# Main-loop matmuls of the channel phase rewritten as three float32r products of high and low parts, with new split buffers, handshakes and SBUF layout

A Trainium2 kernel in raw Bass, reviewed for correctness before it was run.

## The reference

~~~python
import numpy as np
import jax
import jax.numpy as jnp
def _softmax(x, axis=-1):
    return jax.nn.softmax(x, axis=axis)
def _gelu(x):
    return jax.nn.gelu(x, approximate=True)
def _silu(x):
    return jax.nn.silu(x)
def _sigmoid(x):
    return jax.nn.sigmoid(x)
def _layernorm(x, axis=-1, eps=1e-05):
    m = jnp.mean(x, axis=axis, keepdims=True)
    v = jnp.var(x, axis=axis, keepdims=True)
    return (x - m) / jnp.sqrt(v + eps)
def _scatter_add(tgt, idx, src, axis=0):
    return tgt.at[idx].add(src)
def _segment_sum(src, seg, n):
    return jax.ops.segment_sum(src, seg, n)
kernel_name = 'mk_cond_resid_d2_seqx_r2_a2378c'
def setup_inputs(seed: int=0):
    np.random.seed(seed)
    _w = jnp.asarray
    def _rec_inputs():
        import jax
        import jax.numpy as jnp
        _rk = jax.random.key(seed)
        x = -7.109e-05 + 0.9999 * jax.random.normal(jax.random.fold_in(_rk, 1), (128, 128, 2048), jnp.float32)
        _lenS = 128 - jax.random.randint(jax.random.fold_in(_rk, 7), (128,), 0, max(1, 128 // 4) + 1, jnp.int32)
        _lenS2 = 128 - jax.random.randint(jax.random.fold_in(_rk, 8), (128,), 0, max(1, 128 // 4) + 1, jnp.int32)
        itok_B_0_15 = jax.random.randint(jax.random.fold_in(_rk, 11), (128,), 0, 16, jnp.int32)
        itok_B_8_3872 = jax.random.randint(jax.random.fold_in(_rk, 12), (128,), 8, 3873, jnp.int32)
        return (x, itok_B_0_15, itok_B_8_3872)
    x, itok_B_0_15, itok_B_8_3872 = _rec_inputs()
    def _L0_cond_setup():
        import jax, jax.numpy as jnp
        import numpy as np
        NUM_CONDITIONS = 16
        IN_CH = 128
        OUT_CH = 128
        B = 64
        T = 2048
        key = jax.random.key(seed)
        k_x, k_w, k_c = jax.random.split(key, 3)
        x = jax.random.normal(k_x, (B, IN_CH, T), dtype=jnp.float32)
        bound = float(np.sqrt(6.0 / IN_CH))
        weights = jax.random.uniform(k_w, (NUM_CONDITIONS, IN_CH, OUT_CH), dtype=jnp.float32, minval=-bound, maxval=bound)
        condition = jax.random.randint(k_c, (B,), 0, NUM_CONDITIONS, dtype=jnp.int64)
        return {'x': x, 'weights': weights, 'condition': condition}
    _L0_cond_all = _L0_cond_setup()
    _L0_cond_in = {k: v for k, v in _L0_cond_all.items() if k in ('weights',)}
    del _L0_cond_all
    def _L1_cond_setup():
        import math
        import jax, jax.numpy as jnp
        import numpy as np
        H, N, B, L = (128, 64, 16, 2048)
        DT_MIN, DT_MAX = (0.001, 0.1)
        def _get_kernel(log_dt, C, log_A_real, A_imag, length):
            Cc = C[..., 0] + 1j * C[..., 1]
            dt = jnp.exp(log_dt)
            A = -jnp.exp(log_A_real) + 1j * A_imag
            dtA = A * dt[:, None]
            P = dtA[:, :, None] * jnp.arange(length, dtype=jnp.float32)
            Cs = Cc * (jnp.exp(dtA) - 1.0) / A
            K = 2.0 * jnp.einsum('hn,hnl->hl', Cs, jnp.exp(P)).real
            return K
        key = jax.random.key(seed)
        ks = jax.random.split(key, 6)
        u = jax.random.normal(ks[0], (B, H, L), dtype=jnp.float32)
        length = jax.random.randint(ks[1], (B,), 0, L)
        log_dt = jax.random.uniform(ks[2], (H,), dtype=jnp.float32) * (math.log(DT_MAX) - math.log(DT_MIN)) + math.log(DT_MIN)
        C = jax.random.normal(ks[3], (H, N, 2), dtype=jnp.float32)
        log_A_real = jnp.log(0.5 * jnp.ones((H, N), dtype=jnp.float32))
        A_imag = math.pi * jnp.broadcast_to(jnp.arange(N, dtype=jnp.float32), (H, N))
        D = jax.random.normal(ks[4], (H,), dtype=jnp.float32)
        return {'u': u, 'length': length, 'log_dt': log_dt, 'C': C, 'log_A_real': log_A_real, 'A_imag': A_imag, 'D': D}
    _L1_cond_all = _L1_cond_setup()
    _L1_cond_in = {k: v for k, v in _L1_cond_all.items() if k in ('log_dt', 'C', 'log_A_real', 'A_imag', 'D')}
    del _L1_cond_all
    return {'x': x, 'itok_B_0_15': itok_B_0_15, 'itok_B_8_3872': itok_B_8_3872, 'L0_cond_weights': _L0_cond_in['weights'], 'L1_cond_log_dt': _L1_cond_in['log_dt'], 'L1_cond_C': _L1_cond_in['C'], 'L1_cond_log_A_real': _L1_cond_in['log_A_real'], 'L1_cond_A_imag': _L1_cond_in['A_imag'], 'L1_cond_D': _L1_cond_in['D']}
def reference(x, itok_B_0_15, itok_B_8_3872, L0_cond_weights, L1_cond_log_dt, L1_cond_C, L1_cond_log_A_real, L1_cond_A_imag, L1_cond_D):
    import jax
    import jax.numpy as jnp
    def _L0_cond_ref(x, weights, condition):
        import jax, jax.numpy as jnp
        import numpy as np
        NUM_CONDITIONS = 16
        IN_CH = 128
        OUT_CH = 128
        B = 64
        T = 2048
        W = weights[condition]
        return jnp.einsum('bct,bcd->bdt', x, W)
    def _L1_cond_ref(u, length, log_dt, C, log_A_real, A_imag, D):
        import math
        import jax, jax.numpy as jnp
        import numpy as np
        H, N, B, L = (128, 64, 16, 2048)
        DT_MIN, DT_MAX = (0.001, 0.1)
        def _get_kernel(log_dt, C, log_A_real, A_imag, length):
            Cc = C[..., 0] + 1j * C[..., 1]
            dt = jnp.exp(log_dt)
            A = -jnp.exp(log_A_real) + 1j * A_imag
            dtA = A * dt[:, None]
            P = dtA[:, :, None] * jnp.arange(length, dtype=jnp.float32)
            Cs = Cc * (jnp.exp(dtA) - 1.0) / A
            K = 2.0 * jnp.einsum('hn,hnl->hl', Cs, jnp.exp(P)).real
            return K
        Bq, Hq, Lq = u.shape
        mask = (jnp.arange(Lq) < length[:, None]).astype(u.dtype)
        u_m = u * mask[:, None, :]
        kernel = _get_kernel(log_dt, C, log_A_real, A_imag, Lq)
        n = 2 * Lq
        k_f = jnp.fft.rfft(kernel, n=n)
        u_f = jnp.fft.rfft(u_m, n=n)
        y = jnp.fft.irfft(u_f * k_f, n=n)[..., :Lq]
        y = y + u_m * D[:, None]
        return y * mask[:, None, :]
    x = x + _L0_cond_ref(x, L0_cond_weights, itok_B_0_15)
    x = x + _L1_cond_ref(x, itok_B_8_3872, L1_cond_log_dt, L1_cond_C, L1_cond_log_A_real, L1_cond_A_imag, L1_cond_D)
    return x
_drawn_inputs = setup_inputs
def setup_inputs(seed=0):
    import zlib
    import numpy as np
    out = dict(_drawn_inputs(seed))
    spreads = {'L1_cond_log_A_real': (-0.6931471824645996, 0.2)}
    factors = {}
    for name, (base, spread) in spreads.items():
        noise = np.random.default_rng([zlib.crc32(name.encode()), seed]).standard_normal(out[name].shape)
        drawn = base * np.exp(spread * noise) if base else spread * noise
        out[name] = jnp.asarray(drawn.astype(out[name].dtype))
    for name, factor in factors.items():
        out[name] = (out[name] * factor).astype(out[name].dtype)
    return out
~~~

## The kernel before

This version passed the check below.

~~~python
import concourse.bass as bass
from concourse import mybir
from contextlib import ExitStack
B, H, T = 128, 128, 2048
P = 128
N = 64
NCOND = 16
CHUNK = 256
NCH = T // CHUNK
NBLK = T // P
BANK = 512
NQ = T // BANK
SLOTS = 4
ROUND = 12582912.0
LOG2E = 1.4426950408889634
LN2 = (0.693359375, -2.12194440e-4)
TWO_PI = (6.28125, 1.9350051879882812e-3, 3.019915981956752e-7)
INV_2PI = 0.15915494309189535
SIN_SCALE = 6.283185
EXP_POLY = [1 / 5040, 1 / 720, 1 / 120, 1 / 24, 1 / 6, 0.5, 1.0, 1.0]
HIGH, LOW = 17, 16
NEXP = HIGH + LOW
NTRIG = 2 * NEXP
COL_P1, COL_P2, COL_Q1, COL_Q2 = 0, HIGH, 2 * HIGH, 2 * HIGH + LOW
COL_S1, COL_S2, COL_CK, COL_RD, COL_RO, COL_DP = range(NTRIG, NTRIG + 6)
NCOL = NTRIG + 6
HS = 32
C_EYE, C_SWAP, C_ONES, C_TAU, C_OFF, C_EXP, C_DELTA = 0, 128, 256, 384, 384 + NTRIG, 384 + 2 * NTRIG, 384 + 2 * NTRIG + NEXP
NCONST = C_DELTA + CHUNK
def s4d_program(nc, x, cond, length, weights, log_dt, c_in, log_a_real, a_imag, d_in, const_in, out):
    fp32, int32, uint8 = mybir.dt.float32, mybir.dt.int32, mybir.dt.uint8
    ALU = mybir.AluOpType
    ACT = mybir.ActivationFunctionType
    x1_dram = nc.dram_tensor("x1_scratch", (B, H, T), fp32, kind="Internal").ap()
    k_dram = [nc.dram_tensor(f"k_scratch{i}", (P, P + CHUNK), fp32, kind="Internal").ap() for i in range(2)]
    ctx = ExitStack()
    with ctx:
        def sb(name, shape, dt=fp32):
            return ctx.enter_context(nc.sbuf_tensor(name, shape, dt))
        def sem(name):
            return ctx.enter_context(nc.semaphore(name))
        tile = [sb(f"tile{i}", [P, T]) for i in range(SLOTS)]
        side = [sb(f"side{i}", [P, T]) for i in range(SLOTS)]
        u_t = [side[i][:, :].rearrange("s (k b) -> s k b", b=B) for i in range(2)]
        w_sel = [sb(f"w_sel{i}", [P, P]) for i in range(SLOTS)]
        const = sb("const", [P, NCONST])
        eye, swap = const[:, C_EYE:C_EYE + P], const[:, C_SWAP:C_SWAP + P]
        ones = const[:, C_ONES:C_ONES + P]
        tau, off = const[:, C_TAU:C_TAU + NTRIG], const[:, C_OFF:C_OFF + NTRIG]
        tau_exp, delta = const[:, C_EXP:C_EXP + NEXP], const[:, C_DELTA:C_DELTA + CHUNK]
        cond_sb = sb("cond_sb", [1, B], int32)
        len_i = sb("len_i", [P, 1], int32)
        len_f = sb("len_f", [P, 1])
        step_i = sb("step_i", [P, T], int32)
        mask = sb("mask", [P, T], uint8)
        table = sb("table", [P, H, NCOL])
        logs = sb("logs", [P, N + 1])
        aim = sb("aim", [P, N])
        c_sb = sb("c_sb", [P, N, 2])
        exps = sb("exps", [P, N + 1])
        base = sb("base", [P, 24, N])
        trig_arg = sb("trig_arg", [P, 2, N])
        trig_out = sb("trig_out", [P, 2, N])
        turned = sb("turned", [P, 5, P])
        ar_t = sb("ar_t", [P, H])
        f_t = sb("f_t", [P, H])
        d_bc = sb("d_bc", [P, H])
        ex = [sb(f"ex{i}", [P, HS * NEXP]) for i in range(5)]
        ex_i = sb("ex_i", [P, HS * NEXP], int32)
        tg = [sb(f"tg{i}", [P, HS, NTRIG]) for i in range(2)]
        par = [sb(f"par{i}", [P, NCOL]) for i in range(2)]
        outer = [sb(f"outer{i}", [P, 2, CHUNK]) for i in range(2)]
        e_mat = [sb(f"e_mat{i}", [P, CHUNK]) for i in range(2)]
        e_rev = [sb(f"e_rev{i}", [P, CHUNK]) for i in range(2)]
        m_tmp = [sb(f"m_tmp{i}", [P, P]) for i in range(2)]
        m_mat = [sb(f"m_mat{i}", [P, P]) for i in range(2)]
        r_tmp = [sb(f"r_tmp{i}", [P, P]) for i in range(2)]
        r_mat = [sb(f"r_mat{i}", [P, P]) for i in range(2)]
        ck_bc = [sb(f"ck_bc{i}", [P, P]) for i in range(2)]
        b_mat = [sb(f"b_mat{i}", [P, 2, P]) for i in range(2)]
        k_pad = [sb(f"k_pad{i}", [P, P + CHUNK]) for i in range(2)]
        toep = [sb(f"toep{i}", [P, CHUNK]) for i in range(2)]
        state = [sb(f"state{i}", [P, P]) for i in range(2)]
        bank = [ctx.enter_context(nc.psum_tensor(f"bank{i}", [P, BANK], fp32)) for i in range(8)]
        y_bank, t_bank, s_bank, b_bank, k_bank = bank[0:2], bank[2:4], bank[4:6], bank[6], bank[7]
        consts_in = sem("consts_in")
        pads_zeroed = sem("pads_zeroed")
        x_loaded = [sem(f"x_loaded{i}") for i in range(SLOTS)]
        w_loaded = [sem(f"w_loaded{i}") for i in range(SLOTS)]
        mixed = [sem(f"mixed{i}") for i in range(SLOTS)]
        x1_stored = [sem(f"x1_stored{i}") for i in range(SLOTS)]
        mm_done = sem("mm_done")
        dve_step = sem("dve_step")
        pool_step = sem("pool_step")
        steps_made = sem("steps_made")
        base_arg = sem("base_arg")
        base_trig = sem("base_trig")
        base_done = sem("base_done")
        turned_done = sem("turned_done")
        turned_kept = sem("turned_kept")
        sin_arg = sem("sin_arg")
        sin_done = sem("sin_done")
        x1_loaded = [sem(f"x1_loaded{i}") for i in range(SLOTS)]
        x2_stored = [sem(f"x2_stored{i}") for i in range(SLOTS)]
        par_ready = sem("par_ready")
        e_ready = sem("e_ready")
        mats_ready = sem("mats_ready")
        b_made = sem("b_made")
        b_ready = sem("b_ready")
        k_made = sem("k_made")
        k_ready = sem("k_ready")
        k_stored = [sem(f"k_stored{i}") for i in range(2)]
        toep_loaded = [sem(f"toep_loaded{i}") for i in range(2)]
        u_made = sem("u_made")
        u_ready = sem("u_ready")
        s_made = sem("s_made")
        s_ready = sem("s_ready")
        y_made = sem("y_made")
        y_seen = sem("y_seen")
        y_taken = sem("y_taken")
        def exp_steps(eng, link, dst, work, work_i):
            v, k, r, p = work
            link(eng.tensor_scalar(v, v, -87.0, 88.0, ALU.max, ALU.min))
            link(eng.tensor_scalar(k, v, LOG2E, ROUND, ALU.mult, ALU.add))
            link(eng.tensor_scalar(k, k, -ROUND, None, ALU.add))
            link(eng.tensor_scalar(r, k, -LN2[0], None, ALU.mult))
            link(eng.tensor_tensor(r, r, v, ALU.add))
            link(eng.tensor_scalar(v, k, -LN2[1], None, ALU.mult))
            link(eng.tensor_tensor(r, r, v, ALU.add))
            link(eng.tensor_scalar(work_i, k, 127.0, float(2 ** 23), ALU.add, ALU.mult))
            link(eng.tensor_scalar(p, r, EXP_POLY[0], EXP_POLY[1], ALU.mult, ALU.add))
            for c in EXP_POLY[2:]:
                link(eng.tensor_tensor(p, p, r, ALU.mult))
                link(eng.tensor_scalar(p, p, c, None, ALU.add))
            link(eng.tensor_tensor(dst, p, work_i.bitcast(fp32), ALU.mult))
        block = ctx.enter_context(nc.Block())
        NSETUP = 7
        @block.sync
        def _(sp):
            for dst, src in ((const[:, :], const_in),
                             (logs[:, 0:N], log_a_real), (logs[:, N:N + 1], log_dt.rearrange("(h a) -> h a", a=1)),
                             (aim[:, :], a_imag), (c_sb[:, :, :], c_in),
                             (len_i[:, :], length.rearrange("(b a) -> b a", a=1)),
                             (cond_sb[:, :], cond.rearrange("(a b) -> a b", a=1))):
                sp.dma_start(dst, src).then_inc(consts_in, 16)
            sp.dma_start(d_bc[:, :], d_in.rearrange("(a h) -> a h", a=1).to_broadcast([P, H])).then_inc(consts_in, 16)
            sp.wait_ge(consts_in, 16 * (NSETUP + 1))
            def load(b, g, j):
                if not (isinstance(g, int) and g == 0):
                    sp.wait_ge(mixed[j], g)
                sp.dma_start(tile[j][:, :], x[bass.ds(b, 1), :, :].rearrange("a c t -> (a c) t")).then_inc(x_loaded[j], 16)
                which = sp.value_load(cond_sb[0:1, bass.ds(b, 1)], min_val=0, max_val=NCOND - 1)
                sp.dma_start(w_sel[j][:, :], weights[bass.ds(which, 1), :, :].rearrange("a c d -> (a c) d")).then_inc(w_loaded[j], 16)
            def store(b, g, j):
                sp.wait_ge(mixed[j], g + 1)
                sp.dma_start(x1_dram[bass.ds(b, 1), :, :].rearrange("a c t -> (a c) t"), side[j][:, :]).then_inc(x1_stored[j], 16)
            def rows(g):
                for j in range(SLOTS):
                    load(g * SLOTS + j, g, j)
                    if j >= 2:
                        store(g * SLOTS + j - 2, g, j - 2)
                    elif not (isinstance(g, int) and g == 0):
                        store(g * SLOTS + j - 2, g - 1, j + 2)
            rows(0)
            with sp.Fori(1, B // SLOTS) as g:
                rows(g)
            for b in (B - 2, B - 1):
                store(b, B // SLOTS - 1, b % SLOTS)
            for j in range(SLOTS):
                sp.wait_ge(x1_stored[j], 16 * (B // SLOTS))
            def load_x1(h, g, j):
                if not (isinstance(g, int) and g == 0):
                    sp.wait_ge(x2_stored[j], 16 * g)
                sp.dma_start(tile[j][:, :], x1_dram[:, bass.ds(h, 1), :].rearrange("b a t -> b (a t)")).then_inc(x1_loaded[j], 16)
            def make_toeplitz(h, i, n):
                sp.wait_ge(k_ready, h + 1)
                sp.wait_ge(toep_loaded[i], 16 * n)
                sp.dma_start(k_dram[i], k_pad[i][:, :]).then_inc(k_stored[i], 16)
                sp.wait_ge(k_stored[i], 16 * (n + 1))
                skewed = bass.AP(tensor=k_dram[i].tensor, offset=k_dram[i].offset + P, ap=[[P + CHUNK - 1, P], [1, CHUNK]])
                sp.dma_start(toep[i][:, :], skewed).then_inc(toep_loaded[i], 16)
            def store_x2(h, g, j):
                sp.wait_ge(y_taken, NQ * (h + 1))
                sp.dma_start(out[:, bass.ds(h, 1), :].rearrange("b a t -> b (a t)"), tile[j][:, :]).then_inc(x2_stored[j], 16)
            sp.wait_ge(pads_zeroed, 2)
            load_x1(0, 0, 0)
            load_x1(1, 0, 1)
            make_toeplitz(0, 0, 0)
            def channels(g, loads, last):
                for j in range(SLOTS):
                    h = g * SLOTS + j
                    if j < 2:
                        load_x1(h + 2, g, j + 2)
                    elif not last:
                        load_x1(h + 2, g + 1, j - 2)
                    if not (last and j == SLOTS - 1):
                        make_toeplitz(h + 1, (j + 1) % 2, g * 2 + (j + 1) // 2)
                    store_x2(h, g, j)
            channels(0, True, False)
            with sp.Fori(1, H // SLOTS - 1) as g:
                channels(g, True, False)
            channels(H // SLOTS - 1, False, True)
            for j in range(SLOTS):
                sp.wait_ge(x2_stored[j], 16 * (H // SLOTS))
        @block.gpsimd
        def _(pool):
            done = [0]
            def link(ins):
                done[0] += 1
                ins.then_inc(pool_step, 1)
                pool.wait_ge(pool_step, done[0])
            for i in range(2):
                pool.memset(k_pad[i][:, 0:P], 0.0).then_inc(pads_zeroed, 1)
            pool.iota(step_i[:, :], [[1, T]], base=0, channel_multiplier=0).then_inc(steps_made, 1)
            pool.wait_ge(turned_kept, 2)
            pool.wait_ge(consts_in, 16 * (NSETUP + 1))
            def bc(ap, k):
                return ap.unsqueeze(2).to_broadcast([P, HS, k])
            for q in range(H // HS):
                hs = slice(q * HS, (q + 1) * HS)
                w, r = tg[0][:, :, :], tg[1][:, :, :]
                link(pool.tensor_tensor(w, bc(f_t[:, hs], NTRIG), tau.unsqueeze(1).to_broadcast([P, HS, NTRIG]), ALU.mult))
                for last in (False, True):
                    link(pool.tensor_scalar(r, w, ROUND, -ROUND, ALU.add, ALU.add))
                    if last:
                        link(pool.tensor_tensor(table[:, hs, 0:NTRIG], w, r, ALU.subtract))
                    else:
                        link(pool.tensor_tensor(w, w, r, ALU.subtract))
                        link(pool.tensor_tensor(w, w, off.unsqueeze(1).to_broadcast([P, HS, NTRIG]), ALU.add))
                pool.sem_inc(sin_arg, 1)
            for q in range(H // HS):
                hs = slice(q * HS, (q + 1) * HS)
                link(pool.tensor_tensor(ex[0][:, :].rearrange("p (h k) -> p h k", k=NEXP), bc(ar_t[:, hs], NEXP),
                                        tau_exp.unsqueeze(1).to_broadcast([P, HS, NEXP]), ALU.mult))
                exp_steps(pool, link, ex[4][:, :], [e[:, :] for e in ex[0:4]], ex_i[:, :])
                e = ex[4][:, :].rearrange("p (h k) -> p h k", k=NEXP)
                if q == 0:
                    pool.wait_ge(sin_done, 1)
                for col, k0, k in ((COL_P1, 0, HIGH), (COL_P2, 0, HIGH), (COL_Q1, HIGH, LOW), (COL_Q2, HIGH, LOW)):
                    link(pool.tensor_tensor(table[:, hs, col:col + k], table[:, hs, col:col + k], e[:, :, k0:k0 + k], ALU.mult))
            re, im, top = slice(0, N), slice(N, P), HIGH - 1
            link(pool.tensor_copy(table[re, :, COL_RD], table[re, :, COL_P1 + top]))
            link(pool.tensor_scalar(table[im, :, COL_RD], table[im, :, COL_P2 + top], -1.0, None, ALU.mult))
            link(pool.tensor_scalar(table[re, :, COL_RO], table[re, :, COL_P2 + top], -1.0, None, ALU.mult))
            link(pool.tensor_copy(table[im, :, COL_RO], table[im, :, COL_P1 + top]))
            link(pool.tensor_scalar(table[:, :, COL_DP], d_bc[:, :], 1.0, None, ALU.add))
            def make_e(h, i, first):
                if not first:
                    pool.wait_ge(y_made, NQ * (h - 1))
                    pool.wait_ge(k_made, h - 1)
                    pool.wait_ge(k_ready, h - 1)
                pool.tensor_copy(par[i][:, :], table[:, bass.ds(h, 1), :].rearrange("p a k -> p (a k)")).then_inc(par_ready, 1)
                pool.wait_ge(par_ready, h + 1)
                for n, (p0, q0) in enumerate(((COL_P1, COL_Q1), (COL_P2, COL_Q2))):
                    pool.tensor_tensor(outer[i][:, n, :].rearrange("p (a b) -> p a b", b=LOW),
                                       par[i][:, p0:p0 + LOW].unsqueeze(2).to_broadcast([P, LOW, LOW]),
                                       par[i][:, q0:q0 + LOW].unsqueeze(1).to_broadcast([P, LOW, LOW]),
                                       ALU.mult).then_inc(e_ready, 1)
                pool.wait_ge(e_ready, h * 4 + 2)
                pool.tensor_tensor(e_mat[i][:, :], outer[i][:, 0, :], outer[i][:, 1, :], ALU.add).then_inc(e_ready, 1)
                pool.tensor_tensor(e_rev[i][:, :], outer[i][:, 0, CHUNK - 1::-1], outer[i][:, 1, CHUNK - 1::-1], ALU.add).then_inc(e_ready, 1)
            for h in range(2):
                make_e(h, h, True)
            with pool.Fori(1, H // 2) as g:
                for i in range(2):
                    make_e(g * 2 + i, i, False)
        @block.scalar
        def _(act):
            act.wait_ge(base_arg, 1)
            nc.scalar.activation(trig_out[:, :, :], trig_arg[:, :, :], ACT.Sin, scale=SIN_SCALE).then_inc(base_trig, 1)
            act.wait_ge(turned_done, 5)
            for n, dst in enumerate((ar_t[:, :], f_t[:, :], table[:, :, COL_S1], table[:, :, COL_S2])):
                last = nc.scalar.activation(dst, bank[0][:, n * P:(n + 1) * P], ACT.Copy)
            last.then_inc(turned_kept, 1)
            nc.scalar.activation(table[:, :, COL_CK], bank[1][:, 0:P], ACT.Copy).then_inc(turned_kept, 1)
            act.wait_ge(sin_arg, H // HS)
            nc.scalar.activation(table[:, :, 0:NTRIG], table[:, :, 0:NTRIG], ACT.Sin, scale=SIN_SCALE).then_inc(sin_done, 1)
            def keep_b(h, i):
                act.wait_ge(b_made, h + 1)
                nc.scalar.activation(b_mat[i][:, :, :], b_bank[:, 0:2 * P].rearrange("p (a n) -> p a n", a=2), ACT.Copy).then_inc(b_ready, 1)
            def keep_u(h, i, q):
                act.wait_ge(u_made, h * NQ + (q + 1))
                nc.scalar.activation(side[i][:, q * BANK:(q + 1) * BANK], t_bank[q % 2][:, :], ACT.Copy).then_inc(u_ready, 1)
            def keep_s(h, c):
                act.wait_ge(s_made, h * (NCH - 1) + c)
                nc.scalar.activation(state[c % 2][:, :], s_bank[(c - 1) // 4][:, ((c - 1) % 4) * P:((c - 1) % 4 + 1) * P], ACT.Copy).then_inc(s_ready, 1)
            def channel(h, i, last):
                keep_s(h, 1)
                for c in range(1, NCH):
                    if c < NCH - 1:
                        keep_s(h, c + 1)
                    if not last:
                        if c % 2:
                            keep_u(h + 1, 1 - i, c // 2)
                        if c == 4:
                            keep_b(h + 1, 1 - i)
            for q in range(NQ):
                keep_u(0, 0, q)
            keep_b(0, 0)
            with act.Fori(0, H // 2 - 1) as g:
                for i in range(2):
                    channel(g * 2 + i, i, False)
            channel(H - 2, 0, False)
            channel(H - 1, 1, True)
        @block.vector
        def _(dve):
            done = [0]
            def link(ins):
                done[0] += 1
                ins.then_inc(dve_step, 1)
                dve.wait_ge(dve_step, done[0])
            v = nc.vector
            dve.wait_ge(consts_in, 16 * (NSETUP + 1))
            link(v.tensor_copy(len_f[:, :], len_i[:, :]))
            (are, ar, ai, k, r, t, er, xr, xi, nr, den, rd, qr, qi, c2r, c2i, lr, li, w0, w1, w2) = (base[:, n, :] for n in range(21))
            e5 = [e[:, 0:N + 1] for e in ex]
            link(v.tensor_copy(e5[0], logs[:, :]))
            exp_steps(v, link, exps[:, :], e5[0:4], ex_i[:, 0:N + 1])
            dt = exps[:, N:N + 1]
            link(v.tensor_scalar(are, exps[:, 0:N], -1.0, None, ALU.mult))
            link(v.tensor_scalar(ar, are, dt, None, ALU.mult))
            link(v.tensor_scalar(ai, aim[:, :], dt, None, ALU.mult))
            link(v.tensor_scalar(k, ai, INV_2PI, ROUND, ALU.mult, ALU.add))
            link(v.tensor_scalar(k, k, -ROUND, None, ALU.add))
            link(v.tensor_copy(r, ai))
            for part in TWO_PI:
                link(v.scalar_tensor_tensor(r, k, -part, r, ALU.mult, ALU.add))
            link(v.tensor_scalar(trig_arg[:, 0, :], r, INV_2PI, None, ALU.mult))
            link(v.tensor_scalar(w0, trig_arg[:, 0, :], 0.25, None, ALU.add))
            link(v.tensor_scalar(w1, w0, ROUND, -ROUND, ALU.add, ALU.add))
            v.tensor_tensor(trig_arg[:, 1, :], w0, w1, ALU.subtract).then_inc(base_arg, 1)
            e4 = [e[:, 0:N] for e in ex]
            link(v.tensor_copy(e4[0], ar))
            exp_steps(v, link, er, e4[0:4], ex_i[:, 0:N])
            dve.wait_ge(base_trig, 1)
            link(v.tensor_tensor(xr, er, trig_out[:, 1, :], ALU.mult))
            link(v.tensor_tensor(xi, er, trig_out[:, 0, :], ALU.mult))
            link(v.tensor_scalar(nr, xr, -1.0, None, ALU.add))
            link(v.tensor_tensor(w0, are, are, ALU.mult))
            link(v.tensor_tensor(w1, aim[:, :], aim[:, :], ALU.mult))
            link(v.tensor_tensor(den, w0, w1, ALU.add))
            link(v.reciprocal(rd, den))
            def complex_mult(o_re, o_im, a_re, a_im, b_re, b_im, conj=False):
                link(v.tensor_tensor(w0, a_re, b_re, ALU.mult))
                link(v.tensor_tensor(w1, a_im, b_im, ALU.mult))
                link(v.tensor_tensor(o_re, w0, w1, ALU.add if conj else ALU.subtract))
                link(v.tensor_tensor(w0, a_im, b_re, ALU.mult))
                link(v.tensor_tensor(w1, a_re, b_im, ALU.mult))
                link(v.tensor_tensor(o_im, w0, w1, ALU.subtract if conj else ALU.add))
            complex_mult(qr, qi, nr, xi, are, aim[:, :], conj=True)
            link(v.tensor_tensor(qr, qr, rd, ALU.mult))
            link(v.tensor_tensor(qi, qi, rd, ALU.mult))
            complex_mult(c2r, c2i, c_sb[:, :, 0], c_sb[:, :, 1], qr, qi)
            link(v.tensor_scalar(c2r, c2r, 2.0, None, ALU.mult))
            link(v.tensor_scalar(c2i, c2i, 2.0, None, ALU.mult))
            complex_mult(lr, li, c2r, c2i, xr, xi)
            for n, (one, two) in enumerate(((ar, ar), (trig_arg[:, 0, :], trig_arg[:, 0, :]), (lr, lr), (li, li), (c2r, c2i))):
                link(v.tensor_copy(turned[:, n, 0:N], one))
                if n == 2:
                    link(v.tensor_scalar(turned[:, n, N:P], two, -1.0, None, ALU.mult))
                elif n < 4:
                    link(v.tensor_copy(turned[:, n, N:P], two))
                else:
                    v.tensor_copy(turned[:, n, N:P], two).then_inc(base_done, 1)
            dve.wait_ge(steps_made, 1)
            link(v.tensor_scalar(mask[:, :], step_i[:, :], len_f[:, 0:1], None, ALU.is_lt))
            def mix(b, g, j):
                if not (isinstance(g, int) and g == 0):
                    dve.wait_ge(x1_stored[j], g * 16)
                dve.wait_ge(mm_done, b + 1)
                for q in range(NQ):
                    cols = slice(q * BANK, (q + 1) * BANK)
                    last = v.tensor_tensor(side[j][:, cols], bank[(j % 2) * NQ + q][:, :], tile[j][:, cols], ALU.add)
                last.then_inc(mixed[j], 1)
            for j in range(SLOTS):
                mix(j, 0, j)
            with dve.Fori(1, B // SLOTS) as g:
                for j in range(SLOTS):
                    mix(g * SLOTS + j, g, j)
            def mats(h, i):
                dve.wait_ge(par_ready, h + 1)
                if not (isinstance(h, int) and h < 2):
                    dve.wait_ge(y_made, NQ * (h - 1))
                p = par[i]
                v.tensor_scalar(m_tmp[i][:, :], eye, p[:, COL_S1:COL_S1 + 1], None, ALU.mult).then_inc(mats_ready, 1)
                v.tensor_scalar(r_tmp[i][:, :], eye, p[:, COL_RD:COL_RD + 1], None, ALU.mult).then_inc(mats_ready, 1)
                v.tensor_scalar(ck_bc[i][:, :], ones, p[:, COL_CK:COL_CK + 1], None, ALU.mult).then_inc(mats_ready, 1)
                dve.wait_ge(mats_ready, h * 5 + 3)
                v.scalar_tensor_tensor(m_mat[i][:, :], swap, p[:, COL_S2:COL_S2 + 1], m_tmp[i][:, :], ALU.mult, ALU.add).then_inc(mats_ready, 1)
                v.scalar_tensor_tensor(r_mat[i][:, :], swap, p[:, COL_RO:COL_RO + 1], r_tmp[i][:, :], ALU.mult, ALU.add).then_inc(mats_ready, 1)
            def keep_k(h, i, n):
                dve.wait_ge(k_made, h + 1)
                dve.wait_ge(k_stored[i], 16 * n)
                v.scalar_tensor_tensor(k_pad[i][:, P:P + CHUNK], delta, par[i][:, COL_DP:COL_DP + 1], k_bank[:, 0:CHUNK],
                                       ALU.mult, ALU.add).then_inc(k_ready, 1)
            def channel(h, i, j, n, last):
                if not last:
                    mats(h + 1, 1 - i)
                for q in range(NQ):
                    dve.wait_ge(y_made, h * NQ + (q + 1))
                    dve.sem_inc(y_seen, 1)
                    cols = slice(q * BANK, (q + 1) * BANK)
                    v.copy_predicated(tile[j][:, cols], mask[:, cols], y_bank[q % 2][:, :]).then_inc(y_taken, 1)
                    if q == 1 and not last:
                        keep_k(h + 1, 1 - i, n)
            dve.wait_ge(pads_zeroed, 2)
            mats(0, 0)
            keep_k(0, 0, 0)
            def channels(g, last):
                for j in range(SLOTS):
                    channel(g * SLOTS + j, j % 2, j, g * 2 + (j + 1) // 2, last and j == SLOTS - 1)
            channels(0, False)
            with dve.Fori(1, H // SLOTS - 1) as g:
                channels(g, False)
            channels(H // SLOTS - 1, True)
        @block.tensor
        def _(pe):
            mm = nc.tensor.matmul
            pe.wait_ge(consts_in, 16 * (NSETUP + 1))
            pe.wait_ge(base_done, 1)
            for n in range(5):
                nc.tensor.transpose(bank[n // 4][:, (n % 4) * P:(n % 4 + 1) * P], turned[:, n, :], eye).then_inc(turned_done, 1)
            pe.wait_ge(turned_kept, 2)
            def products(b, g, j):
                pe.wait_ge(x_loaded[j], (g + 1) * 16)
                pe.wait_ge(w_loaded[j], (g + 1) * 16)
                if not (isinstance(g, int) and g == 0 and j < 2):
                    pe.wait_ge(mixed[(j + 2) % SLOTS], g + 1 if j >= 2 else g)
                for q in range(NQ):
                    last = mm(bank[(j % 2) * NQ + q][:, :], w_sel[j][:, :], tile[j][:, q * BANK:(q + 1) * BANK], start=True, stop=True)
                last.then_inc(mm_done, 1)
            for j in range(SLOTS):
                products(j, 0, j)
            with pe.Fori(1, B // SLOTS) as g:
                for j in range(SLOTS):
                    products(g * SLOTS + j, g, j)
            for j in range(SLOTS):
                pe.wait_ge(mixed[j], B // SLOTS)
            def turn(h, j, k):
                q = k // 4
                if k % 4 == 0 and not (isinstance(h, int) and h == 0 and q < 2):
                    pe.wait_ge(u_ready, h * NQ + (q - 1))
                ins = nc.tensor.transpose(t_bank[q % 2][:, (k % 4) * P:(k % 4 + 1) * P], tile[j][:, k * P:(k + 1) * P], eye)
                if k % 4 == 3:
                    ins.then_inc(u_made, 1)
            def make_mats(h, i):
                pe.wait_ge(e_ready, h * 4 + 4)
                pe.wait_ge(mats_ready, h * 5 + 5)
                if not (isinstance(h, int) and h == 0):
                    pe.wait_ge(b_ready, h)
                    pe.wait_ge(k_ready, h)
                mm(k_bank[:, 0:CHUNK], ck_bc[i][:, :], e_mat[i][:, :], start=True, stop=True).then_inc(k_made, 1)
                for p in range(2):
                    ins = mm(b_bank[:, p * P:(p + 1) * P], e_rev[i][:, p * P:(p + 1) * P], m_mat[i][:, :], start=True, stop=True)
                ins.then_inc(b_made, 1)
            def drive(h, i, half):
                c0, n = (0, 4) if half == 0 else (4, NCH - 5)
                u = u_t[i].rearrange("s (c p) b -> s c p b", p=2)
                for p in range(2):
                    ins = mm(s_bank[half][:, 0:n * P], b_mat[i][:, p, :], u[:, c0:c0 + n, p, :], start=(p == 0), stop=(p == 1), skip_group_check=True)
                if half == 0:
                    ins.then_inc(s_made, 1)
            def channel(h, i, j, n, g, last):
                pe.wait_ge(b_ready, h + 1)
                pe.wait_ge(u_ready, h * NQ + NQ)
                drive(h, i, 0)
                if not last:
                    jn, gn = (j + 1) % SLOTS, g + (j + 1) // SLOTS
                    pe.wait_ge(x1_loaded[jn], (gn + 1) * 16)
                pe.wait_ge(toep_loaded[i], (n + 1) * 16)
                for c in range(NCH):
                    y = y_bank[(c // 2) % 2]
                    y0 = (c % 2) * CHUNK
                    if c >= 1:
                        pe.wait_ge(s_ready, h * (NCH - 1) + c)
                    if 1 <= c < NCH - 1:
                        at = (c % 4) * P
                        mm(s_bank[c // 4][:, at:at + P], r_mat[i][:, :], state[c % 2][:, :], start=False, stop=True, skip_group_check=True).then_inc(s_made, 1)
                    if c % 2 == 0 and not (isinstance(h, int) and h == 0 and c < 4):
                        pe.wait_ge(y_taken, h * NQ + (c // 2 - 1))
                    ins = mm(y[:, y0:y0 + CHUNK], u_t[i][:, 2 * c, :], toep[i][:, :], start=(c % 2 == 0), stop=False, skip_group_check=True)
                    ins = mm(y[:, y0 + P:y0 + CHUNK], u_t[i][:, 2 * c + 1, :], toep[i][:, 0:P], start=False, stop=(c == 0), skip_group_check=True)
                    if c >= 1:
                        ins = mm(y[:, y0:y0 + CHUNK], state[c % 2][:, :], e_mat[i][:, :], start=False, stop=True, skip_group_check=True)
                    if c % 2:
                        ins.then_inc(y_made, 1)
                    if c == 2:
                        drive(h, i, 1)
                    if not last:
                        turn(h + 1, jn, 2 * c)
                        turn(h + 1, jn, 2 * c + 1)
                        if c == 3:
                            make_mats(h + 1, 1 - i)
            pe.wait_ge(x1_loaded[0], 16)
            for k in range(NBLK):
                turn(0, 0, k)
            make_mats(0, 0)
            def channels(g, last):
                for j in range(SLOTS):
                    channel(g * SLOTS + j, j % 2, j, g * 2 + j // 2, g, last and j == SLOTS - 1)
            channels(0, False)
            with pe.Fori(1, H // SLOTS - 1) as g:
                channels(g, False)
            channels(H // SLOTS - 1, True)
_INS = ["x", "itok_B_0_15", "itok_B_8_3872", "L0_cond_weights", "L1_cond_log_dt", "L1_cond_C",
        "L1_cond_log_A_real", "L1_cond_A_imag", "L1_cond_D"]
def _constants(np):
    c = np.zeros((P, NCONST), np.float32)
    rows = np.arange(P)
    c[rows, C_EYE + rows] = 1.0
    c[rows, C_SWAP + (rows + N) % P] = 1.0
    c[:, C_ONES:C_ONES + P] = 1.0
    high, low = 16.0 * np.arange(HIGH), np.arange(LOW)
    c[:, C_TAU:C_TAU + NTRIG] = np.concatenate([high, high, low, low])
    imag = (rows >= N)[:, None] * 0.25
    o = np.concatenate([np.full(HIGH, 0.25), np.full(HIGH, 0.5), np.full(LOW, 0.25), np.zeros(LOW)])
    c[:, C_OFF:C_OFF + NTRIG] = o + imag * (np.arange(NTRIG) < 2 * HIGH)
    c[:, C_EXP:C_EXP + NEXP] = np.concatenate([high, low])
    c[:, C_DELTA] = 1.0
    return c
def kernel(**inputs):
    import numpy as np
    import concourse.bacc as bacc
    from concourse.bass_utils import run_bass_kernel_spmd
    nc = bacc.Bacc("TRN2", target_bir_lowering=False, num_devices=1)
    arrays, args = {}, []
    for name, a in [(n, np.ascontiguousarray(inputs[n])) for n in _INS] + [("constants", _constants(np))]:
        arrays[f"in_{name}"] = a
        args.append(nc.dram_tensor(f"in_{name}", a.shape, mybir.dt.from_np(a.dtype), kind="ExternalInput").ap())
    out = nc.dram_tensor("out_0", (B, H, T), mybir.dt.float32, kind="ExternalOutput").ap()
    s4d_program(nc, *args[:9], args[9], out)
    r = run_bass_kernel_spmd(nc, [arrays], core_ids=[0])
    return r.results[0]["out_0"]
~~~

## The change

The change replaces the large fp32 matmuls of the state-space phase (input to state, Toeplitz, state to output) with three float32r matmuls over a rounded high part and a residual low part, keeping near-fp32 accuracy at lower TensorE cost. ScalarE or GpSimd writes most high parts, VectorE or GpSimd subtracts to get the low parts, and new semaphores (`u_half`, `b_half`, `s_half`, `s_split`, `toep_split`) carry the handshakes. The state-to-output product runs one chunk later so that the split is off the critical path, and state buffers go to three slots. Space comes from `HS = 16` and from placing `step_i` in `side[0]`.

~~~diff
--- before.py
+++ after.py
@@ -23,13 +23,13 @@
 NTRIG = 2 * NEXP
 COL_P1, COL_P2, COL_Q1, COL_Q2 = 0, HIGH, 2 * HIGH, 2 * HIGH + LOW
 COL_S1, COL_S2, COL_CK, COL_RD, COL_RO, COL_DP = range(NTRIG, NTRIG + 6)
 NCOL = NTRIG + 6
-HS = 32
+HS = 16
 C_EYE, C_SWAP, C_ONES, C_TAU, C_OFF, C_EXP, C_DELTA = 0, 128, 256, 384, 384 + NTRIG, 384 + 2 * NTRIG, 384 + 2 * NTRIG + NEXP
 NCONST = C_DELTA + CHUNK
 def s4d_program(nc, x, cond, length, weights, log_dt, c_in, log_a_real, a_imag, d_in, const_in, out):
-    fp32, int32, uint8 = mybir.dt.float32, mybir.dt.int32, mybir.dt.uint8
+    fp32, fp32r, int32, uint8 = mybir.dt.float32, mybir.dt.float32r, mybir.dt.int32, mybir.dt.uint8
     ALU = mybir.AluOpType
     ACT = mybir.ActivationFunctionType
     x1_dram = nc.dram_tensor("x1_scratch", (B, H, T), fp32, kind="Internal").ap()
     k_dram = [nc.dram_tensor(f"k_scratch{i}", (P, P + CHUNK), fp32, kind="Internal").ap() for i in range(2)]
@@ -40,9 +40,11 @@
         def sem(name):
             return ctx.enter_context(nc.semaphore(name))
         tile = [sb(f"tile{i}", [P, T]) for i in range(SLOTS)]
         side = [sb(f"side{i}", [P, T]) for i in range(SLOTS)]
-        u_t = [side[i][:, :].rearrange("s (k b) -> s k b", b=B) for i in range(2)]
+        u_hi = [sb(f"u_hi{i}", [P, NBLK, B], fp32r) for i in range(2)]
+        u_lo = [sb(f"u_lo{i}", [P, NBLK, B], fp32r) for i in range(2)]
+        u_odd = [side[i][:, 0:T // 2].rearrange("s (c b) -> s c b", b=B) for i in range(2)]
         w_sel = [sb(f"w_sel{i}", [P, P]) for i in range(SLOTS)]
         const = sb("const", [P, NCONST])
         eye, swap = const[:, C_EYE:C_EYE + P], const[:, C_SWAP:C_SWAP + P]
         ones = const[:, C_ONES:C_ONES + P]
@@ -50,9 +52,9 @@
         tau_exp, delta = const[:, C_EXP:C_EXP + NEXP], const[:, C_DELTA:C_DELTA + CHUNK]
         cond_sb = sb("cond_sb", [1, B], int32)
         len_i = sb("len_i", [P, 1], int32)
         len_f = sb("len_f", [P, 1])
-        step_i = sb("step_i", [P, T], int32)
+        step_i = side[0].bitcast(int32)
         mask = sb("mask", [P, T], uint8)
         table = sb("table", [P, H, NCOL])
         logs = sb("logs", [P, N + 1])
         aim = sb("aim", [P, N])
@@ -76,12 +78,19 @@
         m_mat = [sb(f"m_mat{i}", [P, P]) for i in range(2)]
         r_tmp = [sb(f"r_tmp{i}", [P, P]) for i in range(2)]
         r_mat = [sb(f"r_mat{i}", [P, P]) for i in range(2)]
         ck_bc = [sb(f"ck_bc{i}", [P, P]) for i in range(2)]
-        b_mat = [sb(f"b_mat{i}", [P, 2, P]) for i in range(2)]
+        e_hi = [sb(f"e_hi{i}", [P, CHUNK], fp32r) for i in range(2)]
+        e_lo = [sb(f"e_lo{i}", [P, CHUNK], fp32r) for i in range(2)]
+        b_hi = [sb(f"b_hi{i}", [P, 2, P], fp32r) for i in range(2)]
+        b_lo = [sb(f"b_lo{i}", [P, 2, P], fp32r) for i in range(2)]
+        t_hi = [sb(f"t_hi{i}", [P, CHUNK], fp32r) for i in range(2)]
+        t_lo = [sb(f"t_lo{i}", [P, CHUNK], fp32r) for i in range(2)]
         k_pad = [sb(f"k_pad{i}", [P, P + CHUNK]) for i in range(2)]
         toep = [sb(f"toep{i}", [P, CHUNK]) for i in range(2)]
-        state = [sb(f"state{i}", [P, P]) for i in range(2)]
+        state = [sb(f"state{i}", [P, P]) for i in range(3)]
+        s_hi = [sb(f"s_hi{i}", [P, P], fp32r) for i in range(3)]
+        s_lo = [sb(f"s_lo{i}", [P, P], fp32r) for i in range(3)]
         bank = [ctx.enter_context(nc.psum_tensor(f"bank{i}", [P, BANK], fp32)) for i in range(8)]
         y_bank, t_bank, s_bank, b_bank, k_bank = bank[0:2], bank[2:4], bank[4:6], bank[6], bank[7]
         consts_in = sem("consts_in")
         pads_zeroed = sem("pads_zeroed")
@@ -105,17 +114,22 @@
         par_ready = sem("par_ready")
         e_ready = sem("e_ready")
         mats_ready = sem("mats_ready")
         b_made = sem("b_made")
+        b_half = sem("b_half")
         b_ready = sem("b_ready")
         k_made = sem("k_made")
         k_ready = sem("k_ready")
         k_stored = [sem(f"k_stored{i}") for i in range(2)]
         toep_loaded = [sem(f"toep_loaded{i}") for i in range(2)]
         u_made = sem("u_made")
+        u_half = sem("u_half")
         u_ready = sem("u_ready")
         s_made = sem("s_made")
         s_ready = sem("s_ready")
+        s_half = sem("s_half")
+        s_split = sem("s_split")
+        toep_split = sem("toep_split")
         y_made = sem("y_made")
         y_seen = sem("y_seen")
         y_taken = sem("y_taken")
         def exp_steps(eng, link, dst, work, work_i):
@@ -255,11 +269,14 @@
                     pool.tensor_tensor(outer[i][:, n, :].rearrange("p (a b) -> p a b", b=LOW),
                                        par[i][:, p0:p0 + LOW].unsqueeze(2).to_broadcast([P, LOW, LOW]),
                                        par[i][:, q0:q0 + LOW].unsqueeze(1).to_broadcast([P, LOW, LOW]),
                                        ALU.mult).then_inc(e_ready, 1)
-                pool.wait_ge(e_ready, h * 4 + 2)
+                pool.wait_ge(e_ready, h * 6 + 2)
                 pool.tensor_tensor(e_mat[i][:, :], outer[i][:, 0, :], outer[i][:, 1, :], ALU.add).then_inc(e_ready, 1)
+                pool.tensor_tensor(e_hi[i][:, :], outer[i][:, 0, :], outer[i][:, 1, :], ALU.add).then_inc(e_ready, 1)
                 pool.tensor_tensor(e_rev[i][:, :], outer[i][:, 0, CHUNK - 1::-1], outer[i][:, 1, CHUNK - 1::-1], ALU.add).then_inc(e_ready, 1)
+                pool.wait_ge(e_ready, h * 6 + 4)
+                pool.tensor_tensor(e_lo[i][:, :], e_mat[i][:, :], e_hi[i][:, :].bitcast(fp32), ALU.subtract).then_inc(e_ready, 1)
             for h in range(2):
                 make_e(h, h, True)
             with pool.Fori(1, H // 2) as g:
                 for i in range(2):
@@ -276,24 +293,29 @@
             act.wait_ge(sin_arg, H // HS)
             nc.scalar.activation(table[:, :, 0:NTRIG], table[:, :, 0:NTRIG], ACT.Sin, scale=SIN_SCALE).then_inc(sin_done, 1)
             def keep_b(h, i):
                 act.wait_ge(b_made, h + 1)
-                nc.scalar.activation(b_mat[i][:, :, :], b_bank[:, 0:2 * P].rearrange("p (a n) -> p a n", a=2), ACT.Copy).then_inc(b_ready, 1)
+                nc.scalar.activation(b_hi[i][:, :, :], b_bank[:, 0:2 * P].rearrange("p (a n) -> p a n", a=2), ACT.Copy).then_inc(b_half, 1)
             def keep_u(h, i, q):
                 act.wait_ge(u_made, h * NQ + (q + 1))
-                nc.scalar.activation(side[i][:, q * BANK:(q + 1) * BANK], t_bank[q % 2][:, :], ACT.Copy).then_inc(u_ready, 1)
+                blocks = t_bank[q % 2][:, :].rearrange("s (k b) -> s k b", b=B)
+                nc.scalar.activation(u_odd[i][:, 2 * q:2 * q + 2, :], blocks[:, 1::2, :], ACT.Copy)
+                nc.scalar.activation(u_hi[i][:, 4 * q:4 * q + 4, :], blocks, ACT.Copy).then_inc(u_half, 1)
             def keep_s(h, c):
                 act.wait_ge(s_made, h * (NCH - 1) + c)
-                nc.scalar.activation(state[c % 2][:, :], s_bank[(c - 1) // 4][:, ((c - 1) % 4) * P:((c - 1) % 4 + 1) * P], ACT.Copy).then_inc(s_ready, 1)
+                now = s_bank[(c - 1) // 4][:, ((c - 1) % 4) * P:((c - 1) % 4 + 1) * P]
+                nc.scalar.activation(state[c % 3][:, :], now, ACT.Copy).then_inc(s_ready, 1)
+                act.wait_ge(s_ready, h * (NCH - 1) + c)
+                nc.scalar.activation(s_hi[c % 3][:, :], state[c % 3][:, :], ACT.Copy).then_inc(s_half, 1)
             def channel(h, i, last):
                 keep_s(h, 1)
                 for c in range(1, NCH):
                     if c < NCH - 1:
                         keep_s(h, c + 1)
                     if not last:
                         if c % 2:
                             keep_u(h + 1, 1 - i, c // 2)
-                        if c == 4:
+                        if c == 3:
                             keep_b(h + 1, 1 - i)
             for q in range(NQ):
                 keep_u(0, 0, q)
             keep_b(0, 0)
@@ -392,21 +414,54 @@
                 dve.wait_ge(k_made, h + 1)
                 dve.wait_ge(k_stored[i], 16 * n)
                 v.scalar_tensor_tensor(k_pad[i][:, P:P + CHUNK], delta, par[i][:, COL_DP:COL_DP + 1], k_bank[:, 0:CHUNK],
                                        ALU.mult, ALU.add).then_inc(k_ready, 1)
+            def split_b(h, i):
+                dve.wait_ge(b_half, h + 1)
+                v.tensor_tensor(b_lo[i][:, :, :], b_bank[:, 0:2 * P].rearrange("p (a n) -> p a n", a=2),
+                                b_hi[i][:, :, :].bitcast(fp32), ALU.subtract).then_inc(b_ready, 1)
+            def split_u(h, i, q):
+                dve.wait_ge(u_half, h * NQ + (q + 1))
+                v.tensor_tensor(u_lo[i][:, 4 * q:4 * q + 4, :], t_bank[q % 2][:, :].rearrange("s (k b) -> s k b", b=B),
+                                u_hi[i][:, 4 * q:4 * q + 4, :].bitcast(fp32), ALU.subtract).then_inc(u_ready, 1)
+            def split_s(h, c):
+                dve.wait_ge(s_half, h * (NCH - 1) + c)
+                v.tensor_tensor(s_lo[c % 3][:, :], state[c % 3][:, :], s_hi[c % 3][:, :].bitcast(fp32), ALU.subtract).then_inc(s_split, 1)
+            def split_toeplitz(h, i, n):
+                dve.wait_ge(toep_loaded[i], (n + 1) * 16)
+                v.tensor_copy(t_hi[i][:, :], toep[i][:, :]).then_inc(toep_split, 1)
+                dve.wait_ge(toep_split, h * 2 + 1)
+                v.tensor_tensor(t_lo[i][:, :], toep[i][:, :], t_hi[i][:, :].bitcast(fp32), ALU.subtract).then_inc(toep_split, 1)
+            def take_y(h, j, q):
+                dve.wait_ge(y_made, h * NQ + (q + 1))
+                dve.sem_inc(y_seen, 1)
+                cols = slice(q * BANK, (q + 1) * BANK)
+                v.copy_predicated(tile[j][:, cols], mask[:, cols], y_bank[q % 2][:, :]).then_inc(y_taken, 1)
             def channel(h, i, j, n, last):
                 if not last:
                     mats(h + 1, 1 - i)
-                for q in range(NQ):
-                    dve.wait_ge(y_made, h * NQ + (q + 1))
-                    dve.sem_inc(y_seen, 1)
-                    cols = slice(q * BANK, (q + 1) * BANK)
-                    v.copy_predicated(tile[j][:, cols], mask[:, cols], y_bank[q % 2][:, :]).then_inc(y_taken, 1)
-                    if q == 1 and not last:
+                split_s(h, 1)
+                for c in range(1, NCH):
+                    if c < NCH - 1:
+                        split_s(h, c + 1)
+                    if c % 2 == 0:
+                        take_y(h, j, c // 2 - 1)
+                    elif not last and c < NCH - 1:
+                        split_u(h + 1, 1 - i, c // 2)
+                    if not last and c == 3:
                         keep_k(h + 1, 1 - i, n)
+                        split_b(h + 1, 1 - i)
+                take_y(h, j, NQ - 1)
+                if not last:
+                    split_u(h + 1, 1 - i, NQ - 1)
+                    split_toeplitz(h + 1, 1 - i, n)
             dve.wait_ge(pads_zeroed, 2)
             mats(0, 0)
+            for q in range(NQ):
+                split_u(0, 0, q)
             keep_k(0, 0, 0)
+            split_b(0, 0)
+            split_toeplitz(0, 0, 0)
             def channels(g, last):
                 for j in range(SLOTS):
                     channel(g * SLOTS + j, j % 2, j, g * 2 + (j + 1) // 2, last and j == SLOTS - 1)
             channels(0, False)
@@ -443,48 +498,61 @@
                 ins = nc.tensor.transpose(t_bank[q % 2][:, (k % 4) * P:(k % 4 + 1) * P], tile[j][:, k * P:(k + 1) * P], eye)
                 if k % 4 == 3:
                     ins.then_inc(u_made, 1)
             def make_mats(h, i):
-                pe.wait_ge(e_ready, h * 4 + 4)
+                pe.wait_ge(e_ready, h * 6 + 6)
                 pe.wait_ge(mats_ready, h * 5 + 5)
                 if not (isinstance(h, int) and h == 0):
                     pe.wait_ge(b_ready, h)
                     pe.wait_ge(k_ready, h)
                 mm(k_bank[:, 0:CHUNK], ck_bc[i][:, :], e_mat[i][:, :], start=True, stop=True).then_inc(k_made, 1)
                 for p in range(2):
                     ins = mm(b_bank[:, p * P:(p + 1) * P], e_rev[i][:, p * P:(p + 1) * P], m_mat[i][:, :], start=True, stop=True)
                 ins.then_inc(b_made, 1)
+            def split_mm(to, w_hi, w_lo, m_hi, m_lo, start, stop):
+                mm(to, w_hi, m_hi, start=start, stop=False, skip_group_check=True)
+                mm(to, w_hi, m_lo, start=False, stop=False, skip_group_check=True)
+                return mm(to, w_lo, m_hi, start=False, stop=stop, skip_group_check=True)
             def drive(h, i, half):
+                pe.wait_ge(u_ready, h * NQ + (2 * half + 2))
                 c0, n = (0, 4) if half == 0 else (4, NCH - 5)
-                u = u_t[i].rearrange("s (c p) b -> s c p b", p=2)
+                u = [a[i][:, :, :].rearrange("s (c p) b -> s c p b", p=2)[:, c0:c0 + n, :, :] for a in (u_hi, u_lo)]
                 for p in range(2):
-                    ins = mm(s_bank[half][:, 0:n * P], b_mat[i][:, p, :], u[:, c0:c0 + n, p, :], start=(p == 0), stop=(p == 1), skip_group_check=True)
+                    ins = split_mm(s_bank[half][:, 0:n * P], b_hi[i][:, p, :], b_lo[i][:, p, :], u[0][:, :, p, :], u[1][:, :, p, :],
+                                   start=(p == 0), stop=(p == 1))
                 if half == 0:
                     ins.then_inc(s_made, 1)
             def channel(h, i, j, n, g, last):
+                def place(c):
+                    return y_bank[(c // 2) % 2], (c % 2) * CHUNK
+                def from_state(c):
+                    y, y0 = place(c)
+                    pe.wait_ge(s_split, h * (NCH - 1) + c)
+                    ins = split_mm(y[:, y0:y0 + CHUNK], s_hi[c % 3][:, :], s_lo[c % 3][:, :], e_hi[i][:, :], e_lo[i][:, :], start=False, stop=True)
+                    if c % 2:
+                        ins.then_inc(y_made, 1)
                 pe.wait_ge(b_ready, h + 1)
-                pe.wait_ge(u_ready, h * NQ + NQ)
                 drive(h, i, 0)
                 if not last:
                     jn, gn = (j + 1) % SLOTS, g + (j + 1) // SLOTS
                     pe.wait_ge(x1_loaded[jn], (gn + 1) * 16)
-                pe.wait_ge(toep_loaded[i], (n + 1) * 16)
+                pe.wait_ge(toep_split, h * 2 + 2)
                 for c in range(NCH):
-                    y = y_bank[(c // 2) % 2]
-                    y0 = (c % 2) * CHUNK
-                    if c >= 1:
-                        pe.wait_ge(s_ready, h * (NCH - 1) + c)
                     if 1 <= c < NCH - 1:
                         at = (c % 4) * P
-                        mm(s_bank[c // 4][:, at:at + P], r_mat[i][:, :], state[c % 2][:, :], start=False, stop=True, skip_group_check=True).then_inc(s_made, 1)
+                        pe.wait_ge(s_ready, h * (NCH - 1) + c)
+                        mm(s_bank[c // 4][:, at:at + P], r_mat[i][:, :], state[c % 3][:, :], start=False, stop=True, skip_group_check=True).then_inc(s_made, 1)
                     if c % 2 == 0 and not (isinstance(h, int) and h == 0 and c < 4):
                         pe.wait_ge(y_taken, h * NQ + (c // 2 - 1))
-                    ins = mm(y[:, y0:y0 + CHUNK], u_t[i][:, 2 * c, :], toep[i][:, :], start=(c % 2 == 0), stop=False, skip_group_check=True)
-                    ins = mm(y[:, y0 + P:y0 + CHUNK], u_t[i][:, 2 * c + 1, :], toep[i][:, 0:P], start=False, stop=(c == 0), skip_group_check=True)
-                    if c >= 1:
-                        ins = mm(y[:, y0:y0 + CHUNK], state[c % 2][:, :], e_mat[i][:, :], start=False, stop=True, skip_group_check=True)
-                    if c % 2:
-                        ins.then_inc(y_made, 1)
+                    if c % 2 == 0 and c > 0:
+                        pe.wait_ge(u_ready, h * NQ + (c // 2 + 1))
+                    y, y0 = place(c)
+                    split_mm(y[:, y0:y0 + CHUNK], u_hi[i][:, 2 * c, :], u_lo[i][:, 2 * c, :], t_hi[i][:, :], t_lo[i][:, :], start=(c % 2 == 0), stop=False)
+                    mm(y[:, y0 + P:y0 + CHUNK], u_odd[i][:, c, :], toep[i][:, 0:P], start=False, stop=(c == 0), skip_group_check=True)
+                    if c >= 2:
+                        from_state(c - 1)
+                    if c == NCH - 1:
+                        from_state(c)
                     if c == 2:
                         drive(h, i, 1)
                     if not last:
                         turn(h + 1, jn, 2 * c)
~~~

## The check

The check is the build for the chip, then a run in the instruction-level simulator with its race detector on. The run must end, and the outputs must be finite and agree with the reference within bounds. The ways it can end:

A. it passes
B. a data race: two accesses to the same memory (SBUF, PSUM or DRAM) that nothing orders, a PSUM bank conflict among them
C. a semaphore race: a wait that different increments can meet, or an increment or clear that is not ordered with a wait and can change what the wait sees
D. deadlock or hang: instructions wait on each other for ever, whether the build finds the cycle, the simulator stops, or the run times out
E. NaN or inf turns up in an output or on the way
F. wrong values: finite, but they differ from the reference by more than the check allows
G. a read of memory that was never written or still holds another tile's data, or an access out of bounds
H. the build refuses the kernel: no space, an operand or instruction that the hardware rules do not allow, or a check of the builder such as low-precision accumulation
I. the chip stops the program with an error

## The review, before the run

**SBUF space.** This is the tightest place.
- Summing every `sb(...)` per partition gives 212,580 bytes. The largest items are `tile` and `side` at 65,536, `u_hi` and `u_lo` at 32,768, and `table` at 36,864.
- The Trainium skill's SBUF page leaves about 208 KiB after the descriptor scratch. Spare space is about 250 bytes.
- Rounding each tensor up to 32 bytes costs 124 more (`const`, `len_i`, `len_f`, `logs`, `exps`). It still fits, unless the builder reserves a few hundred bytes.

**`step_i = side[0].bitcast(int32)`.** The iota writes it and `steps_made` orders the mask read. The mask op is linked, so VectorE waits for it before `mix` writes `side[0]`. The bitcast is on the handle rather than on a slice, which is a small build risk.

**State slots.** Chunks 1..7 use slots 1,2,0,1,2,0,1.
- `keep_s(c+3)` needs the `s_made` from iteration c+2. By then PE has passed `from_state(c)` in iteration c+1, which waited for `s_split` c. Every reader of the slot is finished.
- Chunk 7 and the next channel's chunk 1 share slot 1. The next `drive(…, 0)` follows `from_state(7)` in PE order and raises the `s_made` that ScalarE waits for. Safe.

**y banks.**
- `from_state(c)` runs in iteration c+1, after that chunk's Toeplitz products. For odd c the new `start=True` is in the other bank. For even c the same bank is touched, but with `start=False`.
- The start at even c clears the bank's bits, so the odd half first overwrites and then accumulates.
- `y_made` rises at c=1,3,5,7, four per channel. Bank reuse waits for `y_taken` at `h*NQ + (c//2 - 1)`, which is the take two quarters earlier.

**t, b and s banks.**
- ScalarE reads `t_bank` twice and raises `u_half`; VectorE reads it next and raises `u_ready`. PE waits for `u_ready` before rewriting the bank, so no two engines share a bank at once. `b_bank` follows the same chain through `b_half` and `b_ready`.
- `s_bank` is rewritten only after `s_ready`. The `s_hi` copy reads SBUF.

**Double-buffered operands.**
- `e_hi` and `e_lo` are rewritten after `y_made` reaches `NQ*(h-1)`, which covers channel h-2's last product.
- `u_hi`, `u_lo`, `u_odd`, `b_hi` and `b_lo` are rewritten behind PE's `u_made` or `b_made` from the following channel.
- `toep` is reloaded after a `k_ready` that follows channel h-2 on PE.
- The `t_hi`/`t_lo` rewrite follows VectorE's own wait on `y_made`.

**Counts.**
- `e_ready` has six increments: two outer, `e_mat`, `e_hi`, `e_rev`, `e_lo`. The waits are +2, +4 and +6. At +4 `e_rev` may still be running, but all increments come in order from one engine.
- `toep_split` has two per channel, with waits +1 and +2. `s_made`, `s_ready`, `s_half` and `s_split` have seven each.
- `sin_arg` rises eight times and its wait is `H // HS`.
- `drive` half 0 reads blocks 0–7 and waits for two quarters; half 1 reads 8–13 and waits for four. Chunk c waits for quarter c//2.

**Deadlock.** One full channel was traced across PE, ScalarE, VectorE and SP.
- PE iteration 3 makes `k_made` and `b_made`. ScalarE and VectorE ask for them at their c=3, after `keep_s(4)`/`split_s(4)`, whose `s_made` PE raises at the start of iteration 3.
- `keep_b` moved from 4 to 3, so `split_b` does not stall ahead of `take_y`.
- The final `split_toeplitz` needs SP's `make_toeplitz(h+1)`, which needs only `k_ready` from c=3 and older stores.
- The prologue and the `last` branches also close.

**Shapes and operand rules.**
- `u_odd` receives blocks 4q+1 and 4q+3 at indices 2q and 2q+1, as its reader expects.
- Each fp32r matmul has both operands fp32r, with 256, 384 or 512 even columns. The 128-column product stays fp32 on both sides.
- Each VectorE subtraction has at most one PSUM input, as the Trainium skill's PSUM page requires.

**Numerics.** High parts are rounded on write and residuals use the rounded bits through `.bitcast(fp32)`. Only low×low is dropped. The recurrence stays fp32. No new read precedes its write.

**Least trust:** the build, for the SBUF margin, the handle bitcast and fp32r outputs on GpSimd.

A 72%, B 5%, C 2%, D 3%, E 1%, F 4%, G 1%, H 11%, I 1%.

Forecast: A

## The result

The version passed the check.

## Which parts matter

Each of these was run through the same check:

- the change without its part at lines 396 to 447 (from `def channel(h, i, j, n, last):`) of the kernel before: deadlocked ("DeadlockException: Deadlock detected! / simulate(): machine quiescent with 26 timeline(s) still parked — deadlock: /   core 0 I-1035: parked on SemWait { wait: SyncWait { sync_type: semaphore, id: 157, ant_name: Some("y_made"), wait_mode: sem_ge_reg, wait_value: None, wait_reg: Some("Pool_tmp_1031") }, receive_overhead_ns: 8 }")

## Why

The orders below are read from the code. The passing run confirms them together, not one by one.

**The VectorE split calls.** These calls are now the only source of `u_ready`, `b_ready`, `s_split` and `toep_split`. The part left out starts at VectorE's `def channel(h, i, j, n, last):` and takes every split with it. It ends at line 447, so it also puts PE's `e_ready` wait in `make_mats` back to `h * 4 + 4`; PE stops before it reaches that wait. That version deadlocked.

- PE's prologue runs `turn(0, 0, k)` for all 16 blocks, then `make_mats(0, 0)`, then the channels. At k = 8, `pe.wait_ge(u_ready, h * NQ + (q - 1))` asks for 1, and without `split_u` nothing raises it.
- GpSimd finishes `make_e` for h = 0 and 1. At h = 2 it reaches `pool.wait_ge(y_made, NQ * (h - 1))`, which asks for 4.
- The increments of `y_made` lie in PE's channels, after the wait where PE stands. So GpSimd waits for PE, and PE waits for the absent VectorE increment.

The message shows only the GpSimd wait on `y_made`, with its value in a register. PE's place is read from the code.

In the full change the VectorE prologue calls `split_u(0, 0, q)` four times and only then `keep_k(0, 0, 0)`. With `keep_k` first, VectorE would wait for `k_made`, which PE raises after the turns, while PE waits at k = 8 (not run).

**Three state slots.** For c up to 6, `from_state(c)` now runs one iteration late, in c+1; `from_state(7)` still runs in iteration 7. `keep_s(c+3)` reuses slot c % 3 and waits for the `s_made` raised in iteration c+2, so PE has already issued `from_state(c)`. That call waited for `s_split`, so VectorE's read is finished too. With two slots, `keep_s(c+2)` would wait for the `s_made` at the top of iteration c+1, which stands before `from_state(c)`. The overwrite would then be unordered with that read (not run).

**y banks.** `start=(c % 2 == 0)` is true only for an even chunk, and it reaches only that chunk's first product. The late `from_state` adds with `start=False`. For even c it shares a bank with the odd chunk's products, which also do not start. For odd c the new start falls in the other bank. Had the first product of every chunk started, the odd chunk's start would have cleared the bits of the even half, and `from_state` would have overwritten that half instead of adding (not run).

**t and b banks.** ScalarE reads first and raises `u_half` or `b_half`. VectorE reads next and raises `u_ready` or `b_ready`. PE rewrites the bank only after the second. If ScalarE still raised `u_ready` itself, PE could rewrite the bank during the VectorE subtraction (not run).

**Counts.** `make_e` makes six increments of `e_ready`, and PE waits for `h * 6 + 6`. `toep_split` rises by two per channel, with waits at +1 and +2.

**Space.** The tensors sum to 212,580 bytes per partition, against about 212,992. `HS = 32` would add 21,120 bytes and a separate `step_i` would add 8,192. Either is over that figure (not run).

**Not settled.** No run isolates the three-slot choice, the sharing of `side[0]`, the move of `keep_b` to c = 3, or the need for each of the three products. The pass shows the accuracy is within bounds, not how a float32r write rounds. The run with a part left out removes many edits at once.

## On a chip

Whether a chip rounds float32r outputs and multiplies float32r operands as the simulator does rests on nothing shown. The `u_odd` copy raises no semaphore and relies on the next ScalarE instruction's `u_half`. The Trainium skill's "TensorE: Matmul & The Clock Gate" calls ScalarE's queue strict FIFO, but it does not say that the earlier copy's bytes have landed when the later increment fires.

## The review in hindsight

The forecast was right. The deciding step was the trace of one full channel across PE, ScalarE, VectorE and SP, together with "`keep_s(c+3)` needs the `s_made` from iteration c+2", which closes the slot reuse that the delayed product opens. The byte count of 212,580 was also decisive, since the build was where it trusted the change least. It checks out tensor by tensor.

One real gap is "The prologue and the `last` branches also close", stated without the order behind it. The prologue has a tight spot: PE needs `u_ready` at 1 for the ninth turn and at 2 for the thirteenth, before it can raise `k_made`, so at least the first two `split_u` calls must stand ahead of `keep_k(0, 0, 0)`. Read from the code, that ninth turn is also where PE stops in the deadlocked run.

The review also did not discuss that the `u_odd` copy has no increment of its own.

## What to carry to other kernels

When a semaphore's increment moves to another engine, find every call that now raises it, prologue included, and check that each call stands ahead of any wait that depends on it. The run without the VectorE part deadlocked: its message shows GpSimd parked on `y_made`, and the code shows PE stopped by the missing `u_ready`, with GpSimd waiting on PE. When a product is delayed by a trip in a bank that is accumulating, check which start clears that bank's bits, since a start clears the whole bank in the quadrants it writes.
